# Two cross-attention layers with a ternary and an FP4 feed-forward network

A Trainium2 kernel in raw Bass, and a series of changes to it. Each change is traced through the code, then its result is given.

The kernel takes 4096 rows in 8 groups of 512, each group being 4 tiles of 128 rows, through two layers of cross-attention and feed-forward work. The tensor engine fills the eight PSUM banks, the scalar and vector engines empty them, the vector engine quantises, GpSimd raises powers and makes some of the low fp16 halves, and SP issues the loads, stores and DMA transposes. `phase_a` and `phase_b` interleave stages of neighbouring groups on each compute engine, with `phase_b` cut into numbered slots. Order between engines comes from counting semaphores: `want` waits for `g * per[name]` plus a count within the group. On the vector engine `settle` waits for every step that `done` has counted.

## The inputs

The reference program's inputs, by name, type and shape:

~~~text
x: float32 [2, 2048, 512]
ctx_1024: float32 [2, 77, 512]
mask_BxS2_bf0: bool [2, 77]
g_xattn: float32 [2]
g_ffn: float32 [2]
L0_xattn_W: float32 [512, 512]
L0_xattn_b: float32 [512]
L0_ffn_w_up: float32 [2048, 512]
L0_ffn_w_down: float32 [512, 2048]
L1_xattn_Wq: float32 [512, 512]
L1_xattn_bq: float32 [512]
L1_xattn_Wkv: float32 [512, 1024]
L1_xattn_bkv: float32 [1024]
L1_xattn_Wout: float32 [512, 512]
L1_xattn_bout: float32 [512]
L1_ffn_gate_w: float32 [2048, 512]
L1_ffn_up_w: float32 [2048, 512]
L1_ffn_down_w: float32 [512, 2048]
L1_ffn_s_in: float32 [1]
L1_ffn_s_in_down: float32 [1]
~~~

## The kernel

This version passes the check below. Parts that the changes do not touch are left out, as marked.

~~~python
import numpy as np
import concourse.bass as bass
from concourse import mybir
from contextlib import ExitStack
F32, F16, BF16, F8 = mybir.dt.float32, mybir.dt.float16, mybir.dt.bfloat16, mybir.dt.float8e4
U8, U16, U32 = mybir.dt.uint8, mybir.dt.uint16, mybir.dt.uint32
ALU = mybir.AluOpType
ACT = mybir.ActivationFunctionType
AX = mybir.AxisListType
P = 128
B, S, D = 2, 2048, 512
M = 77
F = 2048
KD = D // P
KF = F // P
TILES = 4
T = TILES * P
GROUPS = B * S // T
HEADS, HD = 16, 32
HC = P // HD
NC = HEADS // HC
BLOCK = 16
PIECES = F * D // (P * F)
LN_EPS, RMS_EPS = 1e-5, 1e-8
FP4_MAX, FP8_MAX = 6.0, 448.0
SHRINK = 2.0 ** -14
ROUND8 = 1.5 * 2.0 ** 20
FP4_PIECES = [(n, i) for n in range(3) for i in range(PIECES)]
QUANT_PARTS = 5
# ... lines 30 to 33 left out
UP_AT = {NORM2_AT + 3: 0, NORM2_AT + 4: 1, NORM2_AT + 5: 2}
VAR4_AT = TILES * NC + 3
X4_STEPS = {VAR4_AT + 2: (0, 1), VAR4_AT + 3: (2,), VAR4_AT + 4: (3,), VAR4_AT + 5: (4,)}
STEPS = max(TILES * NC + 10, NORM2_AT + 6)
CHUNKS = F // D
UP_SLOTS = TILES * CHUNKS
SLOT_DOWN = 2 * CHUNKS
SLOT_MS = {UP_SLOTS // 2 + 2: 0, UP_SLOTS + 2: 1}
# ... lines 42 to 46 left out
TILE_AT = (2, 9, 16, 23)
GU_AT = {TILE_AT[t] + n: 4 * t + n for t in range(TILES) for n in range(4)}
QUANT_AT = {TILE_AT[t] + 4 + i: (t, q) for t in range(TILES) for i, q in enumerate(((0, 1, 2), (3, 4)))}
POST_AT = {TILE_AT[t] + (10 if t < TILES - 1 else 7): t for t in range(TILES)}
SLOTS = max([SLOT_Q + NC] + [s + 2 for s in POST_AT]) + 1
TAIL_PARTS = ((0, 1), (2,), (3,), (4,))
PREP_SLOTS = SLOT_NORM3 + 3
PREPS = [(m, q) for m in range(len(FP4_PIECES)) for q in range(2, QUANT_PARTS)]
PREP_AT = {s: PREPS[len(PREPS) * s // PREP_SLOTS:len(PREPS) * (s + 1) // PREP_SLOTS] for s in range(PREP_SLOTS)}
POOL_MS = {UP_SLOTS // 2 + 2: 0, UP_SLOTS: 1}
HT_AFTER = {3: 0, 4: 1, 6: 2, 8: 3}
WT_AT = [16 * (TILES * min(m, 2 * PIECES) + max(m - 2 * PIECES, 0)) for m in range(len(FP4_PIECES) + 1)]
WT_DONE = WT_AT[-1]
RADD = bass.bass_isa.ReduceOp.add
RMAX = bass.bass_isa.ReduceOp.max
def build(nc, x, ctx_t, ctx_n, mask, gates, s_in_r, w0, w0_t, b0_c, w_up_t, w_dn_t, wq, bq_c, wkv, bk_c,
          bv_r, wout, bout_r, gate_w, up_w, down_w, out):
    with ExitStack() as ctx:
        def sb(name, shape, dt):
            return ctx.enter_context(nc.sbuf_tensor(name, shape, dt))
# ... lines 67 to 84 left out
        powers = sb("powers", [P, 2, TILES], F32)
        def cols(name, n):
            return sb(name, [P, n], F32)
        gate_in, tg = cols("gate_in", 4), cols("tg", 4)
        s_in = cols("s_in", 2)
        bq, bk, b0 = cols("bq", KD), cols("bk", KD), cols("b0", KD)
        b0_two = sb("b0_two", [P, KD, 2], F32)
        wsum, thr, nthr = cols("wsum", 3), cols("thr", 2), cols("nthr", 2)
        wmax, red = cols("wmax", 3), cols("red", 5)
        wgl, wsc, wg = cols("wgl", 3), cols("wsc", 3), cols("wg", 3)
        x_sc, x_g = cols("x_sc", 1), cols("x_g", 1)
        h_sc, h_g = cols("h_sc", 1), cols("h_g", 1)
        inv, half_cg, kap, kd = cols("inv", 4), cols("half_cg", 1), cols("kap", 1), cols("kd", 1)
        xin = sb("xin", [P, TILES, D], F32)
        xb = sb("xb", [P, TILES, D], F32)
        x3 = sb("x3", [P, TILES, D], F32)
        xt = [sb(f"xt{i}", [P, KD, T], F16) for i in range(2)]
        region = sb("region", [P, 2 * KF * T], F16)
        half = KF * T
        def f16_at(at, *dims):
            return region[:, at:at + dims[0] * dims[1]].rearrange("p (a b) -> p a b", a=dims[0])
# ... lines 106 to 109 left out
        def f32_at(at, n):
            return region[:, at:at + 2 * n].bitcast(F32)
# ... lines 112 to 143 left out
        hqt = sb("hqt", [P, KF, P], BF16)
        th = sb("th", [P, 2, D], F32)
        NB = F // BLOCK
        amax, sc, ex, sr = (cols(n, NB) for n in ("amax", "sc", "ex", "sr"))
        sc_b = sb("sc_b", [P, 2 * NB], BF16)
        flat_down, flat_hqt = (a[:, :, :].rearrange("p a d -> p (a d)") for a in (w_down, hqt))
        xqt_rows = xqt[:, :, :, :].rearrange("p t k c -> p t (k c)")
        NW = PIECES * NB
        kept_w = [a[:, at:at + 2 * NW].bitcast(F32) for a, at in ((flat_down, 0), (flat_down, 2 * NW), (flat_hqt, 0))]
        scale_w = [a[:, at:at + 2 * NW] for a, at in ((flat_down, 4 * NW), (flat_down, 6 * NW), (flat_hqt, 2 * NW))]
        kept = [kept_w[n][:, i * NB:(i + 1) * NB] for n, i in FP4_PIECES]
        scale_b = [scale_w[n][:, 2 * i * NB:2 * (i + 1) * NB] for n, i in FP4_PIECES]
        piece_in = (hid[:, :], x3[:, :, :].rearrange("p t d -> p (t d)"))
# ... lines 157 to 161 left out
        wkv_s = stage_w[:, 4096:8192].rearrange("p (k d) -> p k d", k=KD)
        spare_w = spare.rearrange("p (k d) -> p k d", k=KD)
        hid_w = hid[:, :].rearrange("p (k d) -> p k d", k=KD)
        bank = [ctx.enter_context(nc.psum_tensor(f"bank{i}", [P, D], F32)) for i in range(8)]
        names = ("pool_step pool_const dve_step loaded_small loaded_w0 loaded_w0t loaded_b0 loaded_kv loaded_q "
                 "loaded_o loaded_up loaded_dn loaded_piece0 loaded_piece1 split wout_hi wout_lo ctx_psum ctx_done tern_part tern_done wsum_all "
                 "wmax_part wmax_all piece_read piece_codes wt_done tanh_done").split()
        per = dict(xin=32, var1=1, var2=1, var3=1, var4=2, rstd1=1, rstd2=1, rstd3=1, rstd4=2,
                   xn1=4, xn2=4, xn3=4, tr1=4, tr2=4, tr3=4, xh1=4, xh2=4, xh3=4, xl1=4, xl2=4, xl3=4,
                   sc1=4, nm1=4, ex1=4, p1t=4, p1h=4, p1l=4, o1=4, x1=4,
                   up=16, g32=16, hh=16, hl=16, sq=16, ms=2, rms=2, ht_even=64, ht_odd=64, dn=4, x2=4,
                   qp=4, q32=4, qh=4, ql=4, sc3=16, nm3=16, p3=16, p3t=16, p3h=16,
                   p3l=16, o3=16, on3=4, ott=4, oth=4, otl=4, out3=4, x3=4,
# ... lines 175 to 177 left out
        sm = {n: ctx.enter_context(nc.semaphore("p_" + n)) for n in names}
        sg = {n: ctx.enter_context(nc.semaphore("g_" + n)) for n in per}
# ... lines 180 to 182 left out
        def tile1_at(n, lag):
            return START1.index(n - lag) if n - lag in START1 else None
        def want_ht(eng, g, t):
            want(eng, ("ht_even", "ht_odd")[t % 2], g, 32 * (t // 2 + 1))
        def want(eng, name, g, k=None):
            eng.wait_ge(sg[name], g * per[name] + (per[name] if k is None else k) + ahead.get(name, 0))
        x_g_ap = x.rearrange("b (g t p) d -> g b p t d", t=TILES // B, p=P)
        out_g_ap = out.rearrange("b (g t p) d -> g b p t d", t=TILES // B, p=P)
        block = ctx.enter_context(nc.Block())
        @block.sync
        def _(sp):
            def load(dst, src, name):
                sp.dma_start(dst, src).then_inc(sm[name], 16)
            def load_x(g):
                for b in range(B):
                    sp.dma_start(xin[:, 2 * b:2 * b + 2, :], x_g_ap[g, b]).then_inc(sg["xin"], 16)
            def chunks(w, k):
                return w.rearrange("(k p) d -> p k d", k=k)
# ... lines 201 to 222 left out
            for i in range(2):
                load(stage_dn[i].rearrange("p (k d) -> p k d", k=KF // 2),
                     chunks(w_dn_t, KF)[:, i * KF // 2:(i + 1) * KF // 2, :], "loaded_dn")
            sp.wait_ge(sm["ctx_psum"], 3)
            load(stage_w.rearrange("p (k f) -> p k f", k=KD), chunks(w_up_t, KD), "loaded_up")
            load_x(0)
            sp.wait_ge(sm["split"], 1)
            for m, (n, i) in enumerate(FP4_PIECES):
                if m < 2:
                    sp.wait_ge(sm["ctx_done"], 2)
                else:
                    sp.wait_ge(sm["wmax_part"], m - 1)
                load_piece(piece_in[m % 2], n, i, m)
            def turn(m):
                n, i = FP4_PIECES[m]
                sp.wait_ge(sm["piece_codes"], m + 1)
                if n == 2:
                    sp.dma_start_transpose(w_down[:, :, i * P:(i + 1) * P], hq[:, :]).then_inc(sm["wt_done"], 16)
                else:
                    for t in range(TILES):
                        c = TILES * i + t
                        sp.dma_start_transpose((w_gate, w_gup)[n][:, :, c * P:(c + 1) * P],
                                               hq[:, t * D:(t + 1) * D]).then_inc(sm["wt_done"], 16)
            def turn_ht(g, t):
                done = ("ht_even", "ht_odd")[t % 2]
                for i, made in enumerate(("hh", "hl")):
                    want(sp, made, g, CHUNKS * (t + 1))
                    if t >= 2 and i == 0:
                        want(sp, "dn", g, t - 1)
                    sp.dma_start_transpose(ht[i][:, t % 2], hn[i][:, t % 2]).then_inc(sg[done], 16)
            for m, (n, i) in enumerate(FP4_PIECES):
                if m < 2:
                    sp.wait_ge(sm["wmax_part"], len(FP4_PIECES) - 1 + m)
                else:
                    sp.wait_ge(sm["piece_read"], m - 1)
                load_piece(piece_in[m % 2], n, i, m)
                if m >= 2:
# ... lines 260 to 264 left out
            want(sp, "x2", 0)
            load_x(1)
            def turn_x(g, h):
                want(sp, "xq", g, h + 1)
                if h:
                    want(sp, "xqt", g, 16)
                sp.dma_start_transpose(xqt[:, 2 * h:2 * h + 2].rearrange("p t k c -> p (t k) c"),
                                       hq[:, 2 * h * D:2 * (h + 1) * D]).then_inc(sg["xqt"], 16)
            def turn_h(g, t):
                want(sp, "hq", g, t + 1)
                if t:
                    want(sp, "dn4", g, t)
                sp.dma_start_transpose(hqt[:, :, :], hq[:, :]).then_inc(sg["hqt"], 16)
            def store(g, b):
                want(sp, "out4", g, 2 * b + 2)
                sp.dma_start(out_g_ap[g, b], x3[:, 2 * b:2 * b + 2, :]).then_inc(sg["stored"], 16)
            def turns(g, g1, g2):
                for h in range(2):
                    turn_x(g, h)
                if g1 is not None:
                    turn_ht(g1, 0)
                    turn_ht(g1, 1)
                turn_h(g, 0)
                if g1 is not None:
                    turn_ht(g1, 2)
                    turn_ht(g1, 3)
                turn_h(g, 1)
                store(g, 0)
                turn_h(g, 2)
                if g2 is not None:
                    want(sp, "x2", g1)
                    load_x(g2)
                turn_h(g, 3)
                store(g, 1)
            for g in range(GROUPS - 2):
                turns(g, g + 1, g + 2)
            turns(GROUPS - 2, GROUPS - 1, None)
            turns(GROUPS - 1, None, None)
            want(sp, "stored", GROUPS - 1)
        @block.gpsimd
        def _(pool):
# ... lines 306 to 308 left out
            eng.memset(powers[:, 1, :], 0.5).then_inc(sm["pool_step"], 1)
            pool.wait_ge(sm["pool_step"], 3)
            eng.affine_select(out=ident[:, :], in_=ident[:, :], compare_op=ALU.not_equal, fill=1.0, base=0,
                              pattern=[[-1, P]], channel_multiplier=1).then_inc(sm["pool_const"], 1)
            pool.wait_ge(sm["wout_hi"], 1)
            eng.tensor_tensor(w_o[1][:, :, :], spare_w, w_o[0][:, :, :], ALU.subtract).then_inc(sm["wout_lo"], 1)
            pool.wait_ge(sm["tern_part"], 2)
            eng.tensor_tensor(wsum[:, 1:2], wsum[:, 1:2], wsum[:, 2:3], ALU.add).then_inc(sm["pool_step"], 1)
            pool.wait_ge(sm["pool_step"], 4)
            for i in (1, 0):
                if i == 0:
                    pool.wait_ge(sm["tern_part"], 3)
                eng.partition_all_reduce(red[:, i:i + 1], wsum[:, i:i + 1], P, RADD).then_inc(sm["wsum_all"], 1)
            def root(stage, g):
                want(pool, f"var{stage}", g)
                eng.tensor_tensor(rstd[:, 0, :], ve[:, 0, :], powers[:, 0, :], ALU.pow).then_inc(sg[f"rstd{stage}"], 1)
            def root4(g, a):
                want(pool, "var4", g, a + 1)
                eng.tensor_tensor(rstd[:, 1, 2 * a:2 * a + 2], ve[:, 1, 2 * a:2 * a + 2], powers[:, 0, 0:2],
                                  ALU.pow).then_inc(sg["rstd4"], 1)
            def phase_a(g3, g1):
                if g1 is not None:
                    want(pool, "var2", g1)
                    eng.tensor_tensor(sdev[:, :, :], ve2[:, :, :], powers[:, :, :], ALU.pow).then_inc(sg["rstd2"], 1)
                if g3 is not None:
                    root4(g3, 0)
            def phase_b(g, s4, g1):
                if s4 is not None:
                    root4(s4, 1)
                for s in range(UP_SLOTS):
                    t, n = divmod(s, CHUNKS)
                    ns = slice(n * D, (n + 1) * D)
                    want(pool, "hh", g, s + 1)
                    if t >= 2 and n == 0:
                        want_ht(pool, g, t - 2)
                    eng.tensor_tensor(hn[1][:, t % 2, ns], g32[:, s % 2, :], hn[0][:, t % 2, ns],
                                      ALU.subtract).then_inc(sg["hl"], 1)
                    if s + 1 in POOL_MS:
                        a = POOL_MS[s + 1]
                        want(pool, "ms", g, a + 1)
                        ts = slice(2 * a, 2 * a + 2)
                        eng.tensor_tensor(rms[:, ts], ms[:, ts], powers[:, 1, ts], ALU.pow).then_inc(sg["rms"], 1)
                root(3, g)
                if g1 is not None:
                    root(1, g1)
            root(1, 0)
            phase_a(None, 0)
            pool.wait_ge(sm["wmax_all"], 3)
            eng.partition_all_reduce(red[:, 2:5], wmax[:, :], P, RMAX).then_inc(sm["wsum_all"], 1)
            phase_b(0, None, 1)
            for g in range(GROUPS - 2):
                phase_a(g, g + 1)
                phase_b(g + 1, g, g + 2)
            g = GROUPS - 1
            phase_a(g - 1, g)
            phase_b(g, g - 1, None)
            phase_a(g, None)
            root4(g, 1)
        @block.scalar
        def _(act):
            eng = nc.scalar
            act.wait_ge(sm["loaded_small"], 4 * 16)
            eng.activation(tg[:, :], gate_in[:, :], ACT.Tanh).then_inc(sm["tanh_done"], 1)
            act.wait_ge(sm["loaded_o"], 16)
            eng.activation(w_o[0][:, :, :], spare_w, ACT.Copy).then_inc(sm["wout_hi"], 1)
            dump = w_down[:, :, :].rearrange("p k d -> p (k d)")
            act.wait_ge(sm["loaded_dn"], 2 * 16)
            for i in range(2):
                eng.activation(dump[:, i * F * KD // 2:(i + 1) * F * KD // 2], stage_dn[i], ACT.Abs,
                               accum_out=wsum[:, 1 + i:2 + i]).then_inc(sm["tern_part"], 1)
            act.wait_ge(sm["loaded_up"], 16)
            act.wait_ge(sm["tern_part"], 2)
            eng.activation(dump, stage_w, ACT.Abs, accum_out=wsum[:, 0:1]).then_inc(sm["tern_part"], 1)
            def x_hi(stage, g, t):
# ... lines 383 to 398 left out
            def up(g, s):
# ... lines 400 to 408 left out
                eng.activation(sq[:, :], g32[:, s % 2, :], ACT.Square,
                               accum_out=ssq[:, t, n:n + 1]).then_inc(sg["sq"], 1)
            def tanh4(g, u):
                want(act, "gate", g, u + 1)
                if u >= 2:
                    want(act, "hid", g, u - 1)
                eng.activation(th[:, u % 2, :], bank[4][:, :], ACT.Tanh, scale=half_cg[:, :]).then_inc(sg["th"], 1)
            def query(g, c):
                want(act, "qp", g, c + 1)
                if c >= 2:
                    want(act, "ql", g, c - 1)
                eng.activation(q32[:, c % 2, :], bank[2 + c % 2][:, :], ACT.Identity,
                               bias=bq[:, c:c + 1]).then_inc(sg["q32"], 1)
                eng.activation(qt[0][:, c, :], bank[2 + c % 2][:, :], ACT.Identity,
                               bias=bq[:, c:c + 1]).then_inc(sg["qh"], 1)
            def attend(g, n):
# ... lines 425 to 431 left out
                if n < TILES * NC:
# ... lines 433 to 436 left out
                    for j in range(HC):
                        h = HC * c + j
                        last = eng.activation(p3[:, n % 2, j, :], bank[4 + n % 2][:, j * M:(j + 1) * M], ACT.Exp,
                                              bias=nm3[:, n % 2, j:j + 1], accum_out=rs3[:, t % 2, h:h + 1])
                    last.then_inc(sg["p3"], 1)
                t = tile_at(n, 6)
                if t is not None:
# ... lines 444 to 446 left out
                    eng.activation(ot[0], bank[3][:, :].rearrange("p (k t) -> p k t", k=KD),
                                   ACT.Copy).then_inc(sg["oth"], 1)
            def phase_a(g3, g1):
                for n in range(STEPS):
                    if g1 is not None:
                        stage1(g1, n)
                    if g3 is not None:
                        attend(g3, n)
            def phase_b(g, s4):
                for s in range(SLOTS):
                    if s < UP_SLOTS:
                        up(g, s)
                    if s == SLOT_T3:
                        for t in range(TILES):
                            x_hi(3, g, t)
                    if SLOT_Q <= s < SLOT_Q + NC:
                        query(g, s - SLOT_Q)
                    if s4 is not None and s in GU_AT:
                        tanh4(s4, GU_AT[s])
            phase_a(None, 0)
            phase_b(0, None)
            for g in range(GROUPS - 2):
                phase_a(g, g + 1)
                phase_b(g + 1, g)
            g = GROUPS - 1
            phase_a(g - 1, g)
            phase_b(g, g - 1)
            phase_a(g, None)
            for u in range(4 * TILES):
                tanh4(g, u)
        @block.vector
        def _(dve):
            eng = nc.vector
            steps = [0]
            def done(ins):
                steps[0] += 1
                ins.then_inc(sm["dve_step"], 1)
            def settle():
                dve.wait_ge(sm["dve_step"], steps[0])
            def split(hi, lo, src):
                done(eng.tensor_copy(hi, src))
                settle()
                done(eng.tensor_tensor(lo, src, hi, ALU.subtract))
            for a in (row_one, crow, borow, keys1[0], keys1[1], mrow, row_one_b):
                done(eng.memset(a[:], 0.0))
# ... lines 492 to 502 left out
            settle()
            eng.memset(th[0:1, 0, 0:1], 0.0).then_inc(sm["ctx_done"], 1)
            dve.wait_ge(sm["ctx_psum"], 2)
            for c in range(KD):
# ... lines 507 to 515 left out
            settle()
            eng.tensor_tensor(w_q[1][:, :, :], hid_w, w_q[0][:, :, :], ALU.subtract).then_inc(sm["split"], 1)
            dve.wait_ge(sm["loaded_kv"], 5 * 16)
            dve.wait_ge(sm["tanh_done"], 1)
            for b in range(B):
                done(eng.tensor_scalar(sq[0:M, :], x3[0:M, b, :], tg[0:M, 0:1], None, ALU.mult))
# ... lines 522 to 546 left out
            for b in range(B):
# ... lines 548 to 550 left out
                settle()
            eng.memset(th[0:1, 0, 0:1], 0.0).then_inc(sm["ctx_done"], 1)
            for n, i, w, name, stages in ((1, 1, w_dn, "loaded_dn", stage_dn), (2, 0, w_up, "loaded_up", [stage_w])):
                dve.wait_ge(sm[name], 16 * len(stages))
# ... lines 555 to 567 left out
            def tile_stats(stage, g, src, t):
                done(eng.bn_stats(stats[:, 1 if stage == 4 else 0, t, :], src[:, t, :]))
            def norm_stats(stage, g, tiles=range(TILES)):
                s = 1 if stage == 4 else 0
                ts = slice(tiles[0], tiles[-1] + 1)
                settle()
                for t in tiles:
                    done(eng.bn_aggr(mv[:, s, t, :], stats[:, s, t, :]))
                settle()
                dst = ve2[:, 0, ts] if stage == 2 else ve[:, s, ts]
                if stage == 2:
                    done(eng.tensor_copy(ve2[:, 1, :], mv[:, 0, :, 1]))
                    settle()
                eng.tensor_scalar(dst, mv[:, s, ts, 1], LN_EPS, None, ALU.add).then_inc(sg[f"var{stage}"], 1)
# ... lines 582 to 674 left out
            def quantise(src, scale, gain, parts, last, piece=None, tiles=range(TILES)):
                nt = len(tiles)
                bs, fs = (slice(tiles[0] * n, (tiles[0] + nt) * n) for n in (NB // 4, D))
                peaks, sc_, ex_, sr_ = (a[:, bs] for a in (amax, sc, ex, sr))
                sc_b_ = sc_b[:, 2 * bs.start:2 * bs.stop]
                if piece is not None:
                    sr_, sc_b_ = kept[piece], scale_b[piece]
                code, hq_ = code_all[:, fs], hq[:, fs]
                tops = src.bitcast(BF16).rearrange("p (n two) -> p n two", two=2)[:, :, 1]
                blocks = src.rearrange("p (b j) -> p b j", j=BLOCK)
                nb = NB // 4 * nt
                if 0 in parts:
                    done(eng.tensor_reduce(peaks, blocks, AX.X, ALU.max, apply_absolute_value=True))
                if 1 in parts:
                    block_scales(peaks, sc_, ex_, sr_, sc_b_, scale, gain)
                if 2 in parts:
                    settle()
                    done(eng.tensor_tensor(blocks, blocks, sr_.unsqueeze(2).to_broadcast([P, nb, BLOCK]), ALU.mult))
                if 3 in parts:
                    settle()
                    top = FP4_MAX * SHRINK
                    ins = eng.tensor_scalar(code, tops, top, -top, ALU.min, ALU.max)
                    if piece is not None:
                        ins.then_inc(sm["piece_read"], 1)
                        dve.wait_ge(sm["piece_read"], piece + 1)
                    else:
                        done(ins)
                        settle()
                    done(eng.tensor_scalar(code.bitcast(U16), code.bitcast(U16), 0.5, 2.0 ** -9, ALU.add, ALU.mult))
                    settle()
                    done(eng.tensor_scalar(code.bitcast(U16), code.bitcast(U16), 2.0 ** 9, None, ALU.mult))
                if 4 in parts:
                    settle()
                    pairs, hq_pairs = (a.rearrange("p (b i two) -> p b i two", i=BLOCK // 2, two=2) for a in (code, hq_))
                    wide = sc_b_.rearrange("p (b two) -> p b two", two=2).unsqueeze(2).to_broadcast([P, nb, BLOCK // 2, 2])
                    eng.tensor_tensor(hq_pairs, pairs, wide, ALU.mult).then_inc(last, 1)
            def x4(g, a):
                want(dve, "rstd4", g, a + 1)
                for t in (2 * a, 2 * a + 1):
                    done(eng.tensor_scalar(xb[:, t, :], x3[:, t, :], mv[:, 1, t, 0:1], rstd[:, 1, t:t + 1],
                                           ALU.subtract, ALU.mult))
                settle()
            def quant_x4(g, a, parts):
                src = xb[:, 2 * a:2 * a + 2, :].rearrange("p t d -> p (t d)")
                quantise(src, x_sc[:, :], x_g[:, :], parts, sg["xq"], tiles=(2 * a, 2 * a + 1))
            def hidden(g, u, buf=hid):
                n = u % 4
                want(dve, "th", g, u + 1)
                eng.scalar_tensor_tensor(th[:, u % 2, :], th[:, u % 2, :], 1.0, bank[4][:, :], ALU.add,
                                         ALU.mult).then_inc(sg["hg"], 1)
                want(dve, "hg", g, u + 1)
                want(dve, "gu", g, u + 1)
                eng.tensor_tensor(buf[:, n * D:(n + 1) * D], th[:, u % 2, :], bank[5][:, :], ALU.mult).then_inc(sg["hid"], 1)
            def quant4(g, t, parts, buf=hid):
                want(dve, "hid", g, 4 * t + 4)
                if QUANT_PARTS - 1 in parts:
                    if t:
                        want(dve, "hqt", g, 16 * t)
                    else:
                        want(dve, "xqt", g)
                quantise(buf[:, :], h_sc[:, :], h_g[:, :], parts, sg["hq"])
            def out4(g, t):
                want(dve, "dn4", g, t + 1)
                eng.scalar_tensor_tensor(x3[:, t, :], bank[7][:, :], kd[:, :], x3[:, t, :], ALU.mult,
                                         ALU.add).then_inc(sg["out4"], 1)
            def prepare(m, q):
                n, i = FP4_PIECES[m]
# ... lines 742 to 747 left out
                if q == QUANT_PARTS - 1 and m:
                    dve.wait_ge(sm["wt_done"], WT_AT[m])
                quantise(piece_in[m % 2], None, None, [q], sm["piece_codes"], m)
            def attend(g, n):
# ... lines 752 to 794 left out
            def phase_a(g3, g1):
                for n in range(STEPS):
                    if g3 is not None:
                        attend(g3, n)
                    if g1 is not None:
                        stage1(g1, n)
            def phase_b(g, s4, g1):
                if s4 is not None:
                    norm_stats(4, s4, (2, 3))
                for s in range(SLOTS):
                    if s in SLOT_MS:
                        mean_square(g, SLOT_MS[s])
                    if s - 1 in SLOT_MS:
                        root_scale(g, SLOT_MS[s - 1])
                    if s in SLOT_DOWN2:
                        t = SLOT_DOWN2.index(s)
                        down2(g, t)
                        want(dve, "x2", g, t + 1)
                        tile_stats(3, g, xb, t)
                        if t == TILES - 1:
                            norm_stats(3, g)
                    if s == SLOT_NORM3:
                        norm(3, g, xb)
                    if s == SLOT_T3:
                        for t in range(TILES):
                            x_lo(3, g, t)
                    if SLOT_Q < s <= SLOT_Q + NC:
                        c = s - SLOT_Q - 1
                        want(dve, "qh", g, c + 1)
                        eng.tensor_tensor(qt[1][:, c, :], q32[:, c % 2, :], qt[0][:, c, :],
                                          ALU.subtract).then_inc(sg["ql"], 1)
                    if s == SLOT_NORM1 and g1 is not None:
                        norm1(g1)
                    if s4 is None:
                        for m, q in PREP_AT.get(s, []):
                            prepare(m, q)
                    else:
                        if s in X4_AT:
                            if 0 in X4_AT[s]:
                                x4(s4, 1)
                            quant_x4(s4, 1, X4_AT[s])
                        if s in GU_AT:
                            hidden(s4, GU_AT[s])
                        if s in QUANT_AT:
                            t, q = QUANT_AT[s]
                            quant4(s4, t, q)
                        if s - 2 in POST_AT:
                            out4(s4, POST_AT[s - 2])
            def block_maxima(m):
                n, i = FP4_PIECES[m]
                dve.wait_ge(sm[f"loaded_piece{m % 2}"], 16 * (m // 2 + 1))
                eng.tensor_reduce(kept[m], piece_in[m % 2].rearrange("p (b j) -> p b j", j=BLOCK),
                                  AX.X, ALU.max, apply_absolute_value=True).then_inc(sm["wmax_part"], 1)
            norm1(0)
            for n in range(STEPS):
                stage1(0, n)
                if n % 2 == 0 and n // 2 < len(FP4_PIECES):
                    block_maxima(n // 2)
            dve.wait_ge(sm["wmax_part"], len(FP4_PIECES))
            for n in range(3):
                eng.tensor_reduce(wmax[:, n:n + 1], kept_w[n], AX.X, ALU.max).then_inc(sm["wmax_all"], 1)
            dve.wait_ge(sm["wsum_all"], 3)
            def scalar(out, a, b, op, c=None, op1=None):
                done(eng.tensor_scalar(out, a, b, c, op, op1) if op1 is not None else eng.tensor_scalar(out, a, b, None, op))
                settle()
# ... lines 860 to 865 left out
            scalar(x_g[:, :], s_in[:, 0:1], SHRINK, ALU.mult)
            scalar(inv[:, 0:2], wgl[:, 0:2], s_in[:, 0:1], ALU.mult)
            scalar(inv[:, 2:3], wgl[:, 2:3], s_in[:, 1:2], ALU.mult)
            done(eng.reciprocal(inv[:, 0:3], inv[:, 0:3]))
            settle()
            scalar(half_cg[:, :], inv[:, 0:1], 0.5, ALU.mult)
            scalar(kap[:, :], half_cg[:, :], inv[:, 1:2], ALU.mult)
            scalar(kap[:, :], kap[:, :], s_in[:, 1:2], ALU.mult)
            scalar(h_sc[:, :], kap[:, :], 1 / FP4_MAX, ALU.mult)
            scalar(h_g[:, :], kap[:, :], SHRINK, ALU.mult)
            scalar(kd[:, :], inv[:, 2:3], tg[:, 3:4], ALU.mult)
            phase_b(0, None, 1)
            dve.wait_ge(sm["piece_read"], len(FP4_PIECES))
            dve.wait_ge(sm["wt_done"], WT_DONE)
            for g in range(GROUPS - 2):
                phase_a(g, g + 1)
                phase_b(g + 1, g, g + 2)
            g = GROUPS - 1
            phase_a(g - 1, g)
            phase_b(g, g - 1, None)
            phase_a(g, None)
            norm_stats(4, g, (2, 3))
            x4(g, 1)
            bufs = (hid, xin[:, :, :].rearrange("p t d -> p (t d)"))
            for t in range(TILES):
                for n in range(4):
                    hidden(g, 4 * t + n, bufs[t % 2])
                    if t:
                        quant4(g, t - 1, TAIL_PARTS[n], bufs[(t - 1) % 2])
                    else:
                        quant_x4(g, 1, TAIL_PARTS[n])
                    if t > 1 and n == 2:
                        out4(g, t - 2)
            quant4(g, TILES - 1, range(QUANT_PARTS), bufs[(TILES - 1) % 2])
            for t in (TILES - 2, TILES - 1):
                out4(g, t)
        @block.tensor
        def _(pe):
            mm, tr = nc.tensor.matmul, nc.tensor.transpose
            def product(out, pairs):
                for n, (lhs, rhs) in enumerate(pairs):
                    last = mm(out, lhs, rhs, start=(n == 0), stop=(n == len(pairs) - 1))
                return last
            pe.wait_ge(sm["loaded_w0t"], 2 * 16)
            for c in range(KD):
                cs = slice(c * P, (c + 1) * P)
                last = product(bank[6 + c // 2][:, 256 * (c % 2):256 * (c % 2) + B * M],
                               [(w0t_s[:, k, cs], ct[:, k, :]) for k in range(KD)])
            last.then_inc(sm["ctx_psum"], 1)
            pe.wait_ge(sm["loaded_w0"], 16)
            pe.wait_ge(sm["ctx_done"], 1)
# ... lines 917 to 925 left out
            for b in range(B):
                last = product(bank[4 + b][0:M, :],
                               [(ct[:, k, b * M:(b + 1) * M], wkv_s[:, k, D:2 * D]) for k in range(KD)])
            last.then_inc(sm["ctx_psum"], 1)
            pe.wait_ge(sm["tern_done"], 3)
            def x_t(stage, g, t):
# ... lines 932 to 938 left out
                for k in range(KD):
                    last = tr(bank[t % 2][:, k * P:(k + 1) * P], xn[:, t, k * P:(k + 1) * P], ident[:, :])
                last.then_inc(sg[f"tr{stage}"], 1)
            def stage1(g, n):
                if (u := tile1_at(n, 2)) is not None:
# ... lines 944 to 966 left out
            def up(g, s):
                t, n = divmod(s, CHUNKS)
                if s < 2:
                    want(pe, "xl2", g)
                else:
                    want(pe, "hh", g, s - 1)
                ts = slice(t * P, (t + 1) * P)
                product(bank[s % 2][:, :], [(xt[i][:, k, ts], w_up[:, k, n * D:(n + 1) * D]) for k in range(KD)
                                            for i in range(2)]).then_inc(sg["up"], 1)
            def down(g, t, q, first):
                if q == 0:
                    want_ht(pe, g, t)
                    if t >= 2:
                        want(pe, "x2", g, t - 1)
                    elif not first:
                        want(pe, *(("on3", g - 1) if t == 0 else ("x3", g - 1)))
                for f in range(4 * q, 4 * q + 4):
                    for i in range(2):
                        last = mm(bank[2 + t % 2][:, :], ht[i][:, t % 2, f, :], w_dn[:, f, :],
                                  start=(f == 0 and i == 0), stop=(f == KF - 1 and i == 1))
                if q == 3:
                    last.then_inc(sg["dn"], 1)
            def gate_up(g, u):
                t, n = divmod(u, 4)
                ns = slice(n * D, (n + 1) * D)
                for i, (w, read) in enumerate(((w_gate, "hg"), (w_gup, "hid"))):
                    if u:
                        want(pe, read, g, u)
                    if n == 0 and t % 2 == 0 and i == 0:
                        want(pe, "xqt", g, 16 * (t // 2 + 1))
                    if u == 0 and i == 0:
                        want(pe, "p3", g)
                    last = product(bank[4 + i][:, :], [(xqt[:, t, k, :], w[:, k, ns]) for k in range(KD)])
                    last.then_inc(sg["gate" if i == 0 else "gu"], 1)
            def down4(g, t):
                want(pe, *(("out4", g, t) if t else ("p3l", g)))
                want(pe, "hqt", g, 16 * (t + 1))
                product(bank[7][:, :], [(hqt[:, k, :], w_down[:, k, :]) for k in range(KF)]).then_inc(sg["dn4"], 1)
            def query(g, c):
                if c >= 2:
                    want(pe, "qh", g, c - 1)
                else:
                    want(pe, "x2", g, c + 3)
                cs = slice(c * P, (c + 1) * P)
                product(bank[2 + c % 2][:, :],
                        [pr for k in range(KD) for pr in ((w_q[0][:, k, cs], xt[0][:, k, :]),
                                                          (w_q[0][:, k, cs], xt[1][:, k, :]),
                                                          (w_q[1][:, k, cs], xt[0][:, k, :]))]).then_inc(sg["qp"], 1)
            def attend(g, n):
# ... lines 1016 to 1027 left out
                if 4 <= n <= TILES * NC + 3:
# ... lines 1029 to 1034 left out
                    for j in range(HC):
                        h = HC * c + j
                        es = slice(h * HD, (h + 1) * HD)
                        last = product(bank[2][:, es], [(pt3[0][0:M, m % 2, j, :], vals1[0][:, b, es]),
                                                        (pt3[0][0:M, m % 2, j, :], vals1[1][:, b, es]),
                                                        (pt3[1][0:M, m % 2, j, :], vals1[0][:, b, es])])
                    last.then_inc(sg["o3"], 1)
                if 2 <= n <= TILES * NC + 1:
                    m = n - 2
# ... lines 1044 to 1046 left out
                    for j in range(HC):
                        last = tr(bank[6 + m % 2][0:M, j * P:(j + 1) * P], p3[:, m % 2, j, :], ident[:, :])
                    last.then_inc(sg["p3t"], 1)
                t = tile_at(n, 6)
                if t is not None:
# ... lines 1052 to 1054 left out
                    for k in range(KD):
                        last = tr(bank[3][:, k * P:(k + 1) * P], on3[:, k * P:(k + 1) * P], ident[:, :])
                    last.then_inc(sg["ott"], 1)
                t = tile_at(n, 8)
                if t is not None:
                    want(pe, "otl", g, t + 1)
                    product(bank[3][:, :],
# ... lines 1062 to 1064 left out
                            + [(row_one[:, :], borow[:, :])]).then_inc(sg["out3"], 1)
            def phase_a(g3, g1):
                for n in range(STEPS):
                    if g3 is not None:
                        attend(g3, n)
                    if g1 is not None:
                        stage1(g1, n)
            def phase_b(g, s4):
                for s in range(SLOTS):
                    if s < UP_SLOTS and s not in UP_AT.values():
                        up(g, s)
                    if SLOT_DOWN <= s < SLOT_DOWN + 4 * TILES:
                        down(g, *divmod(s - SLOT_DOWN, 4), s4 is None)
                    if s == SLOT_T3:
                        for t in range(TILES):
                            x_t(3, g, t)
                    if SLOT_Q <= s < SLOT_Q + NC:
                        if s == SLOT_Q:
                            want(pe, "xl3", g)
                        query(g, s - SLOT_Q)
                    if s4 is not None:
                        if s in GU_AT:
                            gate_up(s4, GU_AT[s])
                        if s - 1 in POST_AT:
                            down4(s4, POST_AT[s - 1])
            phase_a(None, 0)
            phase_b(0, None)
            pe.wait_ge(sm["piece_codes"], len(FP4_PIECES))
            pe.wait_ge(sm["wt_done"], WT_DONE)
            for g in range(GROUPS - 2):
                phase_a(g, g + 1)
                phase_b(g + 1, g)
            g = GROUPS - 1
            phase_a(g - 1, g)
            phase_b(g, g - 1)
            phase_a(g, None)
            for u in range(4 * TILES):
                gate_up(g, u)
                if u >= 2 * 4 and u % 4 == 1:
                    down4(g, u // 4 - 2)
            for t in (TILES - 2, TILES - 1):
                down4(g, t)
def kernel(x, ctx_1024, mask_BxS2_bf0, g_xattn, g_ffn, L0_xattn_W, L0_xattn_b, L0_ffn_w_up, L0_ffn_w_down,
           L1_xattn_Wq, L1_xattn_bq, L1_xattn_Wkv, L1_xattn_bkv, L1_xattn_Wout, L1_xattn_bout,
           L1_ffn_gate_w, L1_ffn_up_w, L1_ffn_down_w, L1_ffn_s_in, L1_ffn_s_in_down):
    import concourse.bacc as bacc
    from concourse.bass_utils import run_bass_kernel_spmd
    def rows(a, n):
        return np.broadcast_to(a, (n,) + a.shape)
    def by_chunk(a):
        return a.reshape(KD, P).T
    ctx_1024 = np.asarray(ctx_1024)
    bkv = np.asarray(L1_xattn_bkv)
    arrays = dict(
        x=x, ctx_t=ctx_1024.transpose(2, 0, 1), ctx_n=ctx_1024.transpose(1, 0, 2),
        mask=np.asarray(mask_BxS2_bf0)[None],
        gates=rows(np.concatenate([np.asarray(g_xattn), np.asarray(g_ffn)]), P),
        s_in_r=rows(np.concatenate([np.asarray(L1_ffn_s_in), np.asarray(L1_ffn_s_in_down)]), P),
        w0=L0_xattn_W, w0_t=np.asarray(L0_xattn_W).T, b0_c=by_chunk(np.asarray(L0_xattn_b)),
        w_up_t=np.asarray(L0_ffn_w_up).T, w_dn_t=np.asarray(L0_ffn_w_down).T,
        wq=L1_xattn_Wq, bq_c=by_chunk(np.asarray(L1_xattn_bq)),
        wkv=L1_xattn_Wkv, bk_c=by_chunk(bkv[:D]), bv_r=rows(bkv[D:], M),
        wout=L1_xattn_Wout, bout_r=rows(np.asarray(L1_xattn_bout), 2),
        gate_w=L1_ffn_gate_w, up_w=L1_ffn_up_w, down_w=L1_ffn_down_w)
    nc = bacc.Bacc("TRN2", target_bir_lowering=False, num_devices=1)
    ins, args = {}, {}
    for name, a in arrays.items():
        a = np.ascontiguousarray(a)
        ins[f"in_{name}"] = a
        args[name] = nc.dram_tensor(f"in_{name}", a.shape, mybir.dt.from_np(a.dtype), kind="ExternalInput").ap()
    out = nc.dram_tensor("out_x", (B, S, D), F32, kind="ExternalOutput").ap()
    build(nc, **args, out=out)
    return run_bass_kernel_spmd(nc, [ins], core_ids=[0]).results[0]["out_x"]
~~~

## The check

Each version is built for the chip and then run in the instruction-level simulator with its race detector on. The run must end, and the outputs must be finite and agree with the reference within bounds. A version can fail by a data race (a PSUM bank conflict among them), a semaphore race, a deadlock, NaN or inf, wrong values, a read of memory that it has not written, or a refusal by the build. The simulator fills memory that was never written with NaN and refuses most reads of bytes that still belong to an earlier tile.

## Change 1, to the kernel above

~~~diff
--- before.py
+++ after.py
@@ -165,7 +165,7 @@
         bank = [ctx.enter_context(nc.psum_tensor(f"bank{i}", [P, D], F32)) for i in range(8)]
         names = ("pool_step pool_const dve_step loaded_small loaded_w0 loaded_w0t loaded_b0 loaded_kv loaded_q "
                  "loaded_o loaded_up loaded_dn loaded_piece0 loaded_piece1 split wout_hi wout_lo ctx_psum ctx_done tern_part tern_done wsum_all "
-                 "wmax_part wmax_all piece_read piece_codes wt_done tanh_done").split()
+                 "wmax_part wmax_all pe_passed dve_passed piece_read piece_codes wt_done sp_passed tanh_done").split()
         per = dict(xin=32, var1=1, var2=1, var3=1, var4=2, rstd1=1, rstd2=1, rstd3=1, rstd4=2,
                    xn1=4, xn2=4, xn3=4, tr1=4, tr2=4, tr3=4, xh1=4, xh2=4, xh3=4, xl1=4, xl2=4, xl3=4,
                    sc1=4, nm1=4, ex1=4, p1t=4, p1h=4, p1l=4, o1=4, x1=4,
@@ -247,8 +247,10 @@
                 done = ("ht_even", "ht_odd")[t % 2]
                 for i, made in enumerate(("hh", "hl")):
                     want(sp, made, g, CHUNKS * (t + 1))
+                    sp.sem_inc(sm["sp_passed"])
                     if t >= 2 and i == 0:
                         want(sp, "dn", g, t - 1)
+                        sp.sem_inc(sm["sp_passed"])
                     sp.dma_start_transpose(ht[i][:, t % 2], hn[i][:, t % 2]).then_inc(sg[done], 16)
             for m, (n, i) in enumerate(FP4_PIECES):
                 if m < 2:
@@ -283,12 +285,13 @@
                     turn_x(g, h)
                 if g1 is not None:
                     turn_ht(g1, 0)
-                    turn_ht(g1, 1)
                 turn_h(g, 0)
                 if g1 is not None:
+                    turn_ht(g1, 1)
                     turn_ht(g1, 2)
+                turn_h(g, 1)
+                if g1 is not None:
                     turn_ht(g1, 3)
-                turn_h(g, 1)
                 store(g, 0)
                 turn_h(g, 2)
                 if g2 is not None:
~~~

The change declares three semaphores, adds `sp_passed` increments after the waits in `turn_ht`, and in `turns` moves `turn_ht(g1, 1)` behind `turn_h(g, 0)` and `turn_ht(g1, 3)` behind `turn_h(g, 1)`. Two things are to be checked: whether every wait in SP's new order can be met by engines that do not themselves wait on a later SP transpose, and whether the `sp_passed` increments leave every awaited count unchanged.

The new order on SP is both `turn_x`, `turn_ht(g1, 0)`, `turn_h(g, 0)`, `turn_ht(g1, 1)`, `turn_ht(g1, 2)`, `turn_h(g, 1)`, `turn_ht(g1, 3)`. `turn_h(g, 0)` needs `hq` 1, which DVE makes in slot 7 from the `gate_up` calls of slots 2 to 5. In the printed lines, tile 1 of `ht` is first awaited by `down(g1, 1)` in PE slot 12 and by Pool at `s` = 12. `turn_h(g, 1)` needs `hq` 2 from DVE slot 14 and `dn4` 1 from PE slot 13; these rest on `hqt` 16 and on tile 1 of `ht`, both issued earlier. Tile 3 is first awaited in PE slot 20. Each delayed transpose is therefore issued before the work that needs it.

`sp_passed` enters `names` with this diff, and each diff line that uses it is a `sem_inc`. One group adds 2 + 2 + 3 + 3 = 10 to it. The transposes keep `.then_inc(sg[done], 16)`: two tiles of two planes give 64 on `ht_odd`, and 64 on `ht_even`. The awaited counts stay as they were.

Verdict: it passes the check.

Result: the version passed the check.

## Change 2, on top of change 1

~~~diff
--- before.py
+++ after.py
@@ -285,13 +285,12 @@
                     turn_x(g, h)
                 if g1 is not None:
                     turn_ht(g1, 0)
+                    turn_ht(g1, 1)
                 turn_h(g, 0)
                 if g1 is not None:
-                    turn_ht(g1, 1)
                     turn_ht(g1, 2)
+                    turn_ht(g1, 3)
                 turn_h(g, 1)
-                if g1 is not None:
-                    turn_ht(g1, 3)
                 store(g, 0)
                 turn_h(g, 2)
                 if g2 is not None:
~~~

The change reorders `turns` so that `turn_ht(g1, 1)` comes before `turn_h(g, 0)` and `turn_ht(g1, 3)` before `turn_h(g, 1)`, keeping the `sp_passed` increments. Two things are to be checked: whether the `dn` and `hl` counts that `turn_ht(g1, 3)` awaits can be reached before `turn_h(g, 1)` is issued, and whether each `ht` slot is overwritten only after `down` has read it.

`turn_ht(g1, 3)` waits for `hh` 16, `dn` 2 and `hl` 16. `SLOT_DOWN` is 8, so tile 1's `down` fills PE slots 12 to 15 and posts `dn` 2 there. On the way PE waits for tiles 0 and 1 of `ht`, and in slot 13 `down4(g, 0)` waits for `hqt` 16; SP has issued all three by then. Pool reaches `hl` 16 after `want_ht` for tile 0 at `s` = 8 and tile 1 at `s` = 12. The second `hqt` step, 32, is awaited by `down4(g, 1)` in PE slot 20 and by `quant4` of tile 2 in DVE slot 21, so both counts arrive without `turn_h(g, 1)`.

Tiles 2 and 3 reuse slots 0 and 1 of `ht`. They wait for `dn` 1 and 2, posted by the last matmul of `down` for tiles 0 and 1. Group 1's tiles follow `want(sp, "x2", 0)`, and each later group's follow `turn_h(g, 3)`, which wants `dn4` 3. PE makes that in slot 27, after `down(g1, 3)` ended in slot 23, and matmuls complete in program order. Each slot is read before it is overwritten.

Verdict: it passes the check.

Result: the version passed the check.

## Change 3, on top of change 1

This one passes the check and is taken as given; later changes start from it.

~~~diff
--- before.py
+++ after.py
@@ -57,6 +57,7 @@
 HT_AFTER = {3: 0, 4: 1, 6: 2, 8: 3}
 WT_AT = [16 * (TILES * min(m, 2 * PIECES) + max(m - 2 * PIECES, 0)) for m in range(len(FP4_PIECES) + 1)]
 WT_DONE = WT_AT[-1]
+DVE_STEPS = 141
 RADD = bass.bass_isa.ReduceOp.add
 RMAX = bass.bass_isa.ReduceOp.max
 def build(nc, x, ctx_t, ctx_n, mask, gates, s_in_r, w0, w0_t, b0_c, w_up_t, w_dn_t, wq, bq_c, wkv, bk_c,
@@ -270,12 +271,14 @@
                 want(sp, "xq", g, h + 1)
                 if h:
                     want(sp, "xqt", g, 16)
+                sp.sem_inc(sm["sp_passed"])
                 sp.dma_start_transpose(xqt[:, 2 * h:2 * h + 2].rearrange("p t k c -> p (t k) c"),
                                        hq[:, 2 * h * D:2 * (h + 1) * D]).then_inc(sg["xqt"], 16)
             def turn_h(g, t):
                 want(sp, "hq", g, t + 1)
                 if t:
                     want(sp, "dn4", g, t)
+                sp.sem_inc(sm["sp_passed"])
                 sp.dma_start_transpose(hqt[:, :, :], hq[:, :]).then_inc(sg["hqt"], 16)
             def store(g, b):
                 want(sp, "out4", g, 2 * b + 2)
@@ -299,7 +302,7 @@
                     load_x(g2)
                 turn_h(g, 3)
                 store(g, 1)
-            for g in range(GROUPS - 2):
+            with sp.Fori(0, GROUPS - 2) as g:
                 turns(g, g + 1, g + 2)
             turns(GROUPS - 2, GROUPS - 1, None)
             turns(GROUPS - 1, None, None)
@@ -359,7 +362,7 @@
             pool.wait_ge(sm["wmax_all"], 3)
             eng.partition_all_reduce(red[:, 2:5], wmax[:, :], P, RMAX).then_inc(sm["wsum_all"], 1)
             phase_b(0, None, 1)
-            for g in range(GROUPS - 2):
+            with pool.Fori(0, GROUPS - 2) as g:
                 phase_a(g, g + 1)
                 phase_b(g + 1, g, g + 2)
             g = GROUPS - 1
@@ -468,7 +471,7 @@
                         tanh4(s4, GU_AT[s])
             phase_a(None, 0)
             phase_b(0, None)
-            for g in range(GROUPS - 2):
+            with act.Fori(0, GROUPS - 2) as g:
                 phase_a(g, g + 1)
                 phase_b(g + 1, g)
             g = GROUPS - 1
@@ -480,12 +483,12 @@
         @block.vector
         def _(dve):
             eng = nc.vector
-            steps = [0]
+            steps = [0, 0]
             def done(ins):
-                steps[0] += 1
+                steps[1] += 1
                 ins.then_inc(sm["dve_step"], 1)
             def settle():
-                dve.wait_ge(sm["dve_step"], steps[0])
+                dve.wait_ge(sm["dve_step"], steps[0] + steps[1])
             def split(hi, lo, src):
                 done(eng.tensor_copy(hi, src))
                 settle()
@@ -574,6 +577,7 @@
                 s = 1 if stage == 4 else 0
                 ts = slice(tiles[0], tiles[-1] + 1)
                 settle()
+                dve.sem_inc(sm["dve_passed"])
                 for t in tiles:
                     done(eng.bn_aggr(mv[:, s, t, :], stats[:, s, t, :]))
                 settle()
@@ -880,9 +884,13 @@
             phase_b(0, None, 1)
             dve.wait_ge(sm["piece_read"], len(FP4_PIECES))
             dve.wait_ge(sm["wt_done"], WT_DONE)
-            for g in range(GROUPS - 2):
+            pro = steps[1]
+            with dve.Fori(0, GROUPS - 2) as g:
+                steps[0], steps[1] = g * DVE_STEPS + pro, 0
                 phase_a(g, g + 1)
                 phase_b(g + 1, g, g + 2)
+                assert steps[1] == DVE_STEPS, steps[1]
+            steps[0], steps[1] = (GROUPS - 2) * DVE_STEPS + pro, 0
             g = GROUPS - 1
             phase_a(g - 1, g)
             phase_b(g, g - 1, None)
@@ -973,6 +981,7 @@
                     want(pe, "xl2", g)
                 else:
                     want(pe, "hh", g, s - 1)
+                pe.sem_inc(sm["pe_passed"])
                 ts = slice(t * P, (t + 1) * P)
                 product(bank[s % 2][:, :], [(xt[i][:, k, ts], w_up[:, k, n * D:(n + 1) * D]) for k in range(KD)
                                             for i in range(2)]).then_inc(sg["up"], 1)
@@ -983,6 +992,7 @@
                         want(pe, "x2", g, t - 1)
                     elif not first:
                         want(pe, *(("on3", g - 1) if t == 0 else ("x3", g - 1)))
+                    pe.sem_inc(sm["pe_passed"])
                 for f in range(4 * q, 4 * q + 4):
                     for i in range(2):
                         last = mm(bank[2 + t % 2][:, :], ht[i][:, t % 2, f, :], w_dn[:, f, :],
@@ -1094,7 +1104,7 @@
             phase_b(0, None)
             pe.wait_ge(sm["piece_codes"], len(FP4_PIECES))
             pe.wait_ge(sm["wt_done"], WT_DONE)
-            for g in range(GROUPS - 2):
+            with pe.Fori(0, GROUPS - 2) as g:
                 phase_a(g, g + 1)
                 phase_b(g + 1, g)
             g = GROUPS - 1
~~~

## Change 4, on top of change 3

~~~diff
--- before.py
+++ after.py
@@ -992,7 +992,6 @@
                         want(pe, "x2", g, t - 1)
                     elif not first:
                         want(pe, *(("on3", g - 1) if t == 0 else ("x3", g - 1)))
-                    pe.sem_inc(sm["pe_passed"])
                 for f in range(4 * q, 4 * q + 4):
                     for i in range(2):
                         last = mm(bank[2 + t % 2][:, :], ht[i][:, t % 2, f, :], w_dn[:, f, :],
@@ -1104,7 +1103,7 @@
             phase_b(0, None)
             pe.wait_ge(sm["piece_codes"], len(FP4_PIECES))
             pe.wait_ge(sm["wt_done"], WT_DONE)
-            with pe.Fori(0, GROUPS - 2) as g:
+            for g in range(GROUPS - 2):
                 phase_a(g, g + 1)
                 phase_b(g + 1, g)
             g = GROUPS - 1
~~~

The change unrolls the tensor engine's group loop in Python again and drops the `pe_passed` increment from `down`, while the other engines keep `Fori`. Two things are to be checked: whether the unrolled `want` counts match what the looping engines increment in each group, and whether the waits in `down` still hold its first matmul until `ht` has landed and `bank[2 + t % 2]` is free.

The Python loop calls `phase_a(g, g + 1)` and `phase_b(g + 1, g)` for `g` from 0 to 5, the values the register takes in the other engines' loops. `want` turns them into absolute counts, such as `hh` 16(g + 1) + s − 1 plus the fixed `ahead` term. One SP pass makes four `turn_ht` calls of two transposes at 16 each: 64 on `ht_even` and 64 on `ht_odd`, equal to their `per`. It also makes four `hqt` transposes, 64 in all, and `down4` awaits 16, 32, 48 and 64 of them. PE posts its own `gate`, `gu` and `dn4` 16, 16 and 4 times per group in either form. The counts match.

In `down`, `want_ht(pe, g, t)` asks for `32 * (t // 2 + 1)`, so both planes have reached their full 16. Tiles 2 and 3 then want `x2` 1 and 2 for banks 2 and 3. Tile 0 wants the previous group's `on3`, tile 1 its `x3`. These waits remain ahead of the first `mm`; the deleted line stood behind them and only raised `pe_passed`. The matmul is still held for both data and bank.

Verdict: it passes the check.

Result: the version passed the check.

## Change 5, on top of change 3

~~~diff
--- before.py
+++ after.py
@@ -884,13 +884,9 @@
             phase_b(0, None, 1)
             dve.wait_ge(sm["piece_read"], len(FP4_PIECES))
             dve.wait_ge(sm["wt_done"], WT_DONE)
-            pro = steps[1]
-            with dve.Fori(0, GROUPS - 2) as g:
-                steps[0], steps[1] = g * DVE_STEPS + pro, 0
+            for g in range(GROUPS - 2):
                 phase_a(g, g + 1)
                 phase_b(g + 1, g, g + 2)
-                assert steps[1] == DVE_STEPS, steps[1]
-            steps[0], steps[1] = (GROUPS - 2) * DVE_STEPS + pro, 0
             g = GROUPS - 1
             phase_a(g - 1, g)
             phase_b(g, g - 1, None)
@@ -981,7 +977,6 @@
                     want(pe, "xl2", g)
                 else:
                     want(pe, "hh", g, s - 1)
-                pe.sem_inc(sm["pe_passed"])
                 ts = slice(t * P, (t + 1) * P)
                 product(bank[s % 2][:, :], [(xt[i][:, k, ts], w_up[:, k, n * D:(n + 1) * D]) for k in range(KD)
                                             for i in range(2)]).then_inc(sg["up"], 1)
~~~

The change unrolls the vector engine's group loop in Python again and removes the `pe_passed` increment from `up`, while the tensor engine keeps its `Fori` loop. Two things are to be checked: whether `settle` awaits the right `dve_step` count with `steps[0]` left at zero, and whether the wait in `up` still holds the matmuls into `bank[s % 2]` on every pass of the `Fori` loop.

`steps` starts as `[0, 0]`, and `done` raises `steps[1]` together with `dve_step`. The Python loop no longer resets `steps[1]`, so it enters pass `g` at the count before the loop plus 141g, the per-pass number that the `assert` fixed in the version it starts from. `settle` awaits `steps[0] + steps[1]`, that is 0 plus the running total. This is the sum that `g * DVE_STEPS + pro` gave, and it runs on unbroken behind the loop. `settle` awaits the right count.

In PE's `Fori` loop `up` is called with the register value plus 1; call it h. Apart from any fixed `ahead` term, for `s` below 2 it wants `xl2` 4h + 4, all four tiles. Otherwise it wants `hh` 16h + s − 1, so slots 0 to s − 2 have been posted, and slot s − 2 is the last one to use `bank[s % 2]`. The `wait_ge` stands in PE's stream before `product` and is evaluated afresh from the register in each pass. The deleted line followed the wait and raised only `pe_passed`. The matmuls into the bank are still held.

Verdict: it passes the check.

Result: the version passed the check.
